# A change to a kernel

A Trainium2 kernel in raw Bass. Each change is traced through the code before it is run; then its result is given, and at the end why.

## The inputs

From the reference program:

~~~python
kernel_name = 'mk_conv_seq_d2_conv_nchw512_54bc01'
~~~

The reference program's inputs, by name, type and shape:

~~~text
x: float32 [8, 512, 32, 32]
L0_conv_norm_w: float32 [512]
L0_conv_norm_b: float32 [512]
L0_conv_qkv_w: float32 [1536, 512]
L0_conv_qkv_b: float32 [1536]
L0_conv_proj_w: float32 [512, 512]
L0_conv_proj_b: float32 [512]
L1_conv_norm_w: float32 [512]
L1_conv_norm_b: float32 [512]
L1_conv_proj_w: float32 [1536, 512]
L1_conv_proj_b: float32 [1536]
L1_conv_out_w: float32 [512, 512]
L1_conv_out_b: float32 [512]
~~~

## The kernel

This version passes the check below. Parts that the changes do not touch are left out, as marked.

~~~python
from contextlib import ExitStack
import numpy as np
import concourse.bass as bass
from concourse import mybir
F32 = mybir.dt.float32
F32R = mybir.dt.float32r
I32 = mybir.dt.int32
ALU = mybir.AluOpType
ACT = mybir.ActivationFunctionType
AX = mybir.AxisListType
P = 128
B = 8
LAYERS = 2
C = 512
T = 1024
H = 8
D = C // H
KT = C // P
HALF = 512
NT = T // P
TILES = H * NT
PASSES = LAYERS * B
GROUP = 2 * P
GROUPS = TILES // 2
BLK = T // P
PAIRS = H // 2
PT_STEPS = 2 * NT
NORM_GROUPS = 32
EPS = 1e-5
SCALE = 1.0 / np.sqrt(D)
# ... lines 31 to 39 stand in the diff
        base = [(nc.sbuf_base + 63) // 64 * 64]
        def sb(name, shape, dt, at=None):
            size = int(np.prod(shape[1:])) * 4
            where = base[0] if at is None else at
# ... lines 44 to 51 left out
        wp_hi = sb("wp_hi", [P, KT, C], F32R)
        wp_at = base[0]
        wp_lo = sb("wp_lo", [P, KT, C], F32R)
        wp_raw = sb("wp_raw", [P, KT, C], F32, at=wp_at)
        pt_hi = sb("pt_hi", [P, 2, BLK, GROUP], F32R)
        pt_lo = sb("pt_lo", [P, 2, BLK, GROUP], F32R)
        wv_raw = [sb(f"wv_raw{s}", [P, C], F32) for s in range(2)]
# ... lines 59 to 71 left out
        v_raw = sb("v_raw", [P, BLK, C], F32)
        v_st = [sb(f"v_st{s}", [P, BLK, 2 * D], F32R) for s in range(2)]
        attn = sb("attn", [P, T], F32)
        o_part = [sb(f"o_part{s}", [P, GROUP], F32) for s in range(2)]
        a_hi = sb("a_hi", [P, PAIRS, T], F32R)
        a_lo = sb("a_lo", [P, PAIRS, T], F32R)
# ... lines 78 to 81 left out
        bqk_sb = sb("bqk_sb", [P, LAYERS * H], F32)
        bqk_sc = sb("bqk_sc", [P, LAYERS * H], F32)
# ... lines 84 to 98 left out
        rstd_bits = sb("rstd_bits", [P, KT], I32)
        rstd = rstd_bits[:, :].bitcast(F32)
        norm_a = sb("norm_a", [P, KT], F32)
# ... lines 102 to 109 stand in the diff
        ps_g = ctx.enter_context(nc.psum_tensor("ps_g", [P, HALF], F32))
        s_bank = [ps_s[:, n // 2, (n % 2) * HALF:(n % 2 + 1) * HALF] for n in range(4)]
        t_bank = [ps_t[:, n, :] for n in range(2)]
        o_bank, g_bank = ps_o[:, :], ps_g[:, :]
        stat_bank = t_bank[1]
        out_bank = s_bank + t_bank + [g_bank, o_bank]
        qk_bank = {0: s_bank[0:2], 1: s_bank[2:4]}
        v_bank = 2 * (t_bank + [g_bank, o_bank])
# ... lines 118 to 123 left out
        stacked = [sem(f"stacked{s}") for s in range(2)]
# ... lines 125 to 132 left out
        wp_ready = sem("wp_ready")
# ... lines 134 to 138 left out
        qk_evac = sem("qk_evac")
# ... lines 140 to 142 left out
        v_evac = sem("v_evac")
        v_hi_done = sem("v_hi_done")
        v_ready = sem("v_ready")
        scores_ready = sem("scores_ready")
        min_ready = sem("min_ready")
        exp_ready = sem("exp_ready")
# ... lines 149 to 151 left out
        hi_ready = sem("hi_ready")
        lo_ready = sem("lo_ready")
        pv_done = sem("pv_done")
# ... lines 155 to 157 left out
        a_ready = sem("a_ready")
        proj_acc = sem("proj_acc")
# ... lines 160 to 168 left out
        def next_pass(i):
            return within(i + 1 - (i + 1) // PASSES, 0, PASSES - 1)
        def lo_at(n, half):
            return 2 * n + half + 1 + LO_CREDIT
        def sum_at(g):
            return g + 1 + SUM_CREDIT
        def a_at(pair, k):
            return 4 * pair + k + 1 + SPLIT_CREDIT
        def pv_at(g):
            return g + 1 + PV_CREDIT
# ... lines 179 to 185 stand in the diff
        block = ctx.enter_context(nc.Block())
        @block.sync
        def _(sp):
# ... lines 189 to 197 left out
            def stack(hd, s):
                sp.wait_ge(qk_split, 2 * hd + 2)
                for swapped, straight in ((hi_sw, hi_st), (lo_sw, lo_st)):
                    sp.dma_start(f32(swapped[s][D:P, :]), f32(straight[s][0:D, :])).then_inc(stacked[s], 16)
                    sp.dma_start(f32(swapped[s][0:D, 0:HALF]), f32(straight[s][D:P, 0:HALF])).then_inc(stacked[s], 16)
            def load_res(i, o, done):
                with sp.If(i < B):
                    sp.dma_start(stage[o][:, :], x[within(i, 0, B - 1), o * P:(o + 1) * P, :]).then_inc(done, 16)
                with sp.Else():
                    sp.dma_start(stage[o][:, :], mid[within(i - B, 0, B - 1), o * P:(o + 1) * P, :]).then_inc(done, 16)
# ... lines 208 to 222 left out
            with sp.Fori(0, PASSES) as i:
                layer = i // B
                nxt = within(i + 1 - (i + 1) // PASSES, 0, PASSES - 1)
                next_layer = within(nxt // B, 0, LAYERS - 1)
                hd0 = H * i
                sp.wait_ge(qk_acc, 2 * hd0 + 2)
                load_wqk(layer * H + 2, 0)
                stack(hd0, 0)
                with sp.Fori(0, PAIRS - 1) as p:
                    for e in range(2):
                        hh = 2 * p + e
                        wait_alone(sp, qk_acc, 2 * (hd0 + hh + 2))
                        if e == 0:
                            load_wqk(within(layer * H + hh + 3, 0, LAYERS * H - 1), 1)
                        else:
                            with sp.If(p < PAIRS - 2):
                                load_wqk(within(layer * H + hh + 3, 0, LAYERS * H - 1), 0)
                            with sp.Else():
                                load_wqk(next_layer * H, 0)
                        stack(hd0 + hh + 1, 1 - e)
                wait_alone(sp, qk_acc, 2 * (hd0 + H))
                with sp.If(nxt < B):
                    load_x(x, within(nxt, 0, B - 1))
                with sp.Else():
                    load_x(mid, within(nxt - B, 0, B - 1))
                load_wqk(next_layer * H + 1, 1)
                stack(hd0 + H - 1, 1)
# ... lines 250 to 255 left out
                wait_alone(sp, transposed, 2 * TILES * (i + 1))
                load_res(i, 0, res_loaded_p)
                load_res(i, 1, res_loaded_p)
                with sp.If(i < PASSES - 1):
# ... lines 260 to 266 stand in the diff
                    with sp.Else():
                        sp.dma_start(out[within(i - B, 0, B - 1), o * P:(o + 1) * P, :], stage[o][:, :]).then_inc(out_stored, 16)
                with sp.If(i < B):
                    with sp.If(i > B - 2):
                        load_wp(1)
            sp.wait_ge(out_stored, stored_before(PASSES))
        @block.gpsimd
        def _(pool):
            def split_wqk(hd, s, pair):
                wait_alone(pool, wqk_loaded[s], 16 * (pair + 1))
                nc.gpsimd.tensor_scalar(wqk_hi[s][:, :, :], wqk_raw[s][:, :, :], 1.0, 1.0, ALU.mult, ALU.mult).then_inc(wqk_hi_done, 1)
                pool.wait_ge(wqk_hi_done, hd + 1)
                nc.gpsimd.tensor_tensor(wqk_lo[s][:, :, :], wqk_raw[s][:, :, :], f32(wqk_hi[s][:, :, :]),
                                        ALU.subtract).then_inc(wqk_ready, 1)
            def split_wv(seq, k):
                wait_alone(pool, wv_loaded[k % 2], 16 * (2 * seq + k // 2 + 1))
                nc.gpsimd.tensor_scalar(wv_hi[:, k, :], wv_raw[k % 2][:, :], 1.0, 1.0, ALU.mult, ALU.mult).then_inc(wv_hi_done, 1)
                wv_low(seq, k)
            def wv_low(seq, k):
                pool.wait_ge(wv_hi_done, KT * seq + k + 1)
                nc.gpsimd.tensor_tensor(wv_lo[:, k, :], wv_raw[k % 2][:, :], f32(wv_hi[:, k, :]),
                                        ALU.subtract).then_inc(wv_ready, 1)
            def split_wp(layer, k):
# ... lines 290 to 292 left out
                nc.gpsimd.tensor_tensor(wp_lo[:, k, :], wp_raw[:, k, :], f32(wp_hi[:, k, :]),
                                        ALU.subtract).then_inc(wp_ready, 1)
            def split_qk(hd, s, half):
                cols = slice(half * HALF, (half + 1) * HALF)
                wait_alone(pool, qk_evac, 2 * hd + half + 1)
                nc.gpsimd.tensor_scalar(hi_st[s][:, cols], qk[:, cols], 1.0, 1.0, ALU.mult, ALU.mult).then_inc(qk_hi_done, 1)
                pool.wait_ge(qk_hi_done, 2 * hd + half + 1)
                nc.gpsimd.tensor_tensor(lo_st[s][:, cols], qk[:, cols], f32(hi_st[s][:, cols]),
                                        ALU.subtract).then_inc(qk_split, 1)
            def v_low(hd, hh, s):
                pool.wait_ge(v_hi_done, hd + 1)
                nc.gpsimd.tensor_tensor(v_st[s][:, :, D:2 * D], v_raw[:, :, bass.ds(hh * D, D)],
                                        f32(v_st[s][:, :, 0:D]), ALU.subtract).then_inc(v_ready, 1)
            def normalise(n, m):
                wait_alone(pool, rcp_ready, n + 1)
                nc.gpsimd.tensor_scalar(probs[m % 2][:, :], probs[m % 2][:, :], row_rcp[:, m % 4:m % 4 + 1], 1.0,
                                        ALU.mult, ALU.mult).then_inc(probs_ready, 1)
            def x_normalise(seq, c):
                if c == 0:
                    wait_alone(pool, chain, CHAIN * (seq + 1))
                nc.gpsimd.tensor_scalar(x_raw[:, c, :], x_raw[:, c, :], norm_a[:, c:c + 1], norm_b[:, c:c + 1],
                                        ALU.mult, ALU.add).then_inc(xn_f32, 1)
            nc.gpsimd.memset(scratch[:, 4:6], 0.0).then_inc(a_ready, SPLIT_CREDIT)
            nc.gpsimd.memset(scratch[:, 6:8], 0.0).then_inc(out_stored, STORE_CREDIT)
            split_wqk(0, 0, 0)
# ... lines 318 to 323 left out
            split_wqk(1, 1, 0)
            def attn_split(pair, p, k):
                cols = slice(k * GROUP, (k + 1) * GROUP)
                src = attn[:, cols].rearrange("p (o t) -> p o t", o=1)
                hi, lo = a_hi[:, bass.ds(p, 1), cols], a_lo[:, bass.ds(p, 1), cols]
# ... lines 329 to 366 stand in the diff
                split_qk(hd0, 0, 1)
                split_wqk(hd0 + 2, 0, PAIRS * i + 1)
                with pool.If(i - B * (i // B) < 1):
                    for k in range(KT):
                        split_wp(i // B, k)
# ... lines 372 to 381 stand in the diff
                if before:
                    act.wait_ge(qk_split, 2 * hd + half - 1)
                wait_alone(act, qk_acc, 2 * hd + half + 1)
                nc.scalar.activation(qk[:, half * HALF:(half + 1) * HALF], bank, ACT.Identity,
                                     bias=bqk_sc[:, bass.ds(col, 1)], scale=qk_scale[:, :]).then_inc(qk_evac, 1)
            def v_high(hd, hh, s, groups):
                if groups is not None:
                    act.wait_ge(pv_done, pv_at(groups - 1))
                nc.scalar.copy(v_st[s][:, :, 0:D], v_raw[:, :, bass.ds(hh * D, D)]).then_inc(v_hi_done, 1)
            def exponential(n, m, old):
                act.wait_ge(min_ready, n + 1)
                if old is not None:
                    act.wait_ge(transposed, old)
                nc.scalar.activation(probs[m % 2][:, :], ps_s[:, m % 2, :], ACT.Exp, bias=row_min[:, m % 4:m % 4 + 1],
                                     scale=-1.0, accum_out=row_sum[:, m % 4:m % 4 + 1]).then_inc(exp_ready, 1)
            def high_part(n, m, half):
                act.wait_ge(transposed, 2 * n + half + 1)
                nc.scalar.copy(pt_hi[:, m // 2 % 2, 4 * half:4 * half + 4, (m % 2) * P:(m % 2 + 1) * P],
                               ps_t[:, half, :].rearrange("p (b t) -> p b t", b=4)).then_inc(hi_ready, 1)
            def other_half(g, k):
                src, dst = (slice(D, P), slice(0, D)) if k < 4 else (slice(0, D), slice(D, P))
                act.wait_ge(pv_done, pv_at(g))
                nc.scalar.copy(o_part[k % 2][dst, :], ps_o[src, 0:GROUP]).then_inc(part_ready, 1)
            def x_high(seq, c):
                act.wait_ge(xn_f32, KT * seq + c + 1)
                nc.scalar.copy(xn_hi[:, c, :], x_raw[:, c, :]).then_inc(xn_hi_done, 1)
            def wv_high(seq, k):
                wait_alone(act, wv_loaded[k % 2], 16 * (2 * seq + k // 2 + 1))
                nc.scalar.copy(wv_hi[:, k, :], wv_raw[k % 2][:, :]).then_inc(wv_hi_done, 1)
            def attn_high(pair, p, k):
                cols = slice(k * GROUP, (k + 1) * GROUP)
                act.wait_ge(attn_ready, sum_at(8 * pair + 4 + k))
                nc.scalar.copy(a_hi[:, bass.ds(p, 1), cols],
                               attn[:, cols].rearrange("p (o t) -> p o t", o=1)).then_inc(a_hi_done, 1)
# ... lines 416 to 424 left out
            x_normalise_first(3)
            act.wait_ge(xn_f32, 4)
            nc.scalar.copy(xn_hi[:, 2, :], x_raw[:, 2, :]).then_inc(xn_hi_done, 1)
# ... lines 428 to 468 stand in the diff
                evac_qk(hd0, col, 0, qk_bank[0][0], False)
                evac_qk(hd0, col, 1, qk_bank[0][1], False)
                evac_qk(hd0 + 1, col + 1, 0, qk_bank[1][0], True)
                evac_qk(hd0 + 1, col + 1, 1, qk_bank[1][1], True)
# ... lines 473 to 483 stand in the diff
                dve.wait_ge(scores_ready, n + 1)
                nc.vector.tensor_reduce(row_min[:, m % 4:m % 4 + 1], ps_s[:, m % 2, :], AX.X, ALU.min).then_inc(min_ready, 1)
            def reciprocal(n, m):
                dve.wait_ge(exp_ready, n + 1)
                nc.vector.reciprocal(row_rcp[:, m % 4:m % 4 + 1], row_sum[:, m % 4:m % 4 + 1]).then_inc(rcp_ready, 1)
            def low_part(n, m, half):
                dve.wait_ge(hi_ready, 2 * n + half + 1)
                place = (slice(None), m // 2 % 2, slice(4 * half, 4 * half + 4), slice((m % 2) * P, (m % 2 + 1) * P))
                nc.vector.tensor_tensor(pt_lo[place], ps_t[:, half, :].rearrange("p (b t) -> p b t", b=4),
                                        f32(pt_hi[place]), ALU.subtract).then_inc(lo_ready, 1)
            def add_halves(pair, lay, p, k):
                rows = slice(0, D) if k < 4 else slice(D, P)
                cols = slice((k % 4) * GROUP, (k % 4 + 1) * GROUP)
                dve.wait_ge(part_ready, 8 * pair + k + 1)
                if k < 4:
                    dve.wait_ge(a_ready, a_at(pair - 1, k))
                nc.vector.scalar_tensor_tensor(out=attn[rows, cols], in0=ps_o[rows, 0:GROUP],
                                               scalar=bv_sb[rows, bass.ds(lay * KT + p, 1)], in1=o_part[k % 2][rows, :],
                                               op0=ALU.add, op1=ALU.add).then_inc(attn_ready, 1)
            def half_stats(seq, c):
                dve.wait_ge(x_loaded[c], 16 * (seq + 1))
                nc.vector.bn_stats(bn_part[:, c, 0:6], x_raw[:, c, 0:HALF])
                nc.vector.bn_stats(bn_part[:, c, 6:12], x_raw[:, c, HALF:T]).then_inc(half_stat_ready, 1)
            def channel_stats(seq, c):
                wait_alone(dve, half_stat_ready, KT * seq + c + 1)
                nc.vector.bn_aggr(bn[:, c, :], bn_part[:, c, :]).then_inc(stat_ready, 1)
# ... lines 510 to 512 left out
            def group_spread(seq):
                dve.wait_ge(stat_sum, 2 * seq + 1)
                link(nc.vector.tensor_copy(gmean[:, :], stat_bank[:, 0:KT]), seq, 1)
                link(nc.vector.tensor_tensor(work[:, :], bn[:, :, 0], gmean[:, :], ALU.subtract), seq, 2)
                link(nc.vector.tensor_tensor(work[:, :], work[:, :], work[:, :], ALU.mult), seq, 3)
                link(nc.vector.tensor_tensor(spread[:, :], work[:, :], bn[:, :, 1], ALU.add), seq, 4)
            def norm_coefs(seq, lay):
# ... lines 520 to 531 left out
                link(nc.vector.tensor_tensor(norm_a[:, :], rstd, nw_sb[:, bass.ds(lay * KT, KT)], ALU.mult), seq, 18)
                link(nc.vector.tensor_tensor(work[:, :], gmean[:, :], norm_a[:, :], ALU.mult), seq, 19)
                nc.vector.tensor_tensor(norm_b[:, :], nb_sb[:, bass.ds(lay * KT, KT)], work[:, :],
# ... lines 535 to 538 left out
                                        ALU.subtract).then_inc(xn_ready, 1)
            def evac_v(i, b):
                dve.wait_ge(v_acc, 8 * i + b + 1)
# ... lines 542 to 548 stand in the diff
                                               op0=ALU.add, op1=ALU.add).then_inc(out_ready, 1)
            nc.vector.memset(scratch[:, 0:1], 0.0).then_inc(lo_ready, LO_CREDIT)
            nc.vector.memset(scratch[:, 1:2], 0.0).then_inc(attn_ready, SUM_CREDIT)
            nc.vector.memset(scratch[:, 2:3], 0.0).then_inc(out_ready, OUT_CREDIT)
            nc.vector.memset(scratch[:, 3:4], 0.0).then_inc(pv_done, PV_CREDIT)
            nc.vector.memset(qk_scale[0:D, :], -SCALE)
            nc.vector.memset(qk_scale[D:P, :], 1.0).then_inc(setup_done, 1)
            for c in range(KT):
                half_stats(0, c)
                if c > 0:
                    channel_stats(0, c - 1)
            channel_stats(0, KT - 1)
            group_spread(0)
            dve.wait_ge(const_loaded, 16 * 3)
            norm_coefs(0, 0)
            for c in range(KT):
                x_low(0, c)
# ... lines 566 to 616 stand in the diff
            def mac(bank, stat, mov, n, first, last):
                hi_lo = ((0, 0), (0, 1), (1, 0))[n % 3]
                return nc.tensor.matmul(bank, stat[hi_lo[0]](n // 3), mov[hi_lo[1]](n // 3), start=first, stop=last)
            def qk_part(half, bank, s, lo, hi):
                stat = (lambda k: wqk_hi[s][:, k, :], lambda k: wqk_lo[s][:, k, :])
                mov = tuple((lambda k, xn=xn: xn[:, k, half * HALF:(half + 1) * HALF]) for xn in (xn_hi, xn_lo))
                for n in range(lo, hi):
                    mm = mac(bank, stat, mov, n, n == 0, n == 3 * KT - 1)
                if hi == 3 * KT:
                    mm.then_inc(qk_acc, 1)
            def values(b, lo=0, hi=3 * KT):
                stat = tuple((lambda k, xn=xn: xn[:, k, b * P:(b + 1) * P]) for xn in (xn_hi, xn_lo))
                mov = (lambda k: wv_hi[:, k, :], lambda k: wv_lo[:, k, :])
                for n in range(lo, hi):
                    mm = mac(v_bank[b], stat, mov, n, n == 0, n == 3 * KT - 1)
                if hi == 3 * KT:
                    mm.then_inc(v_acc, 1)
            def project(q, lo, hi):
                o, half = q // 2, q % 2
                stat = tuple((lambda k, w=w: w[:, k, o * P:(o + 1) * P]) for w in (wp_hi, wp_lo))
                mov = tuple((lambda k, a=a: a[:, k, half * HALF:(half + 1) * HALF]) for a in (a_hi, a_lo))
                for n in range(lo, hi):
                    mm = mac(out_bank[q], stat, mov, n, n == 0, n == 3 * KT - 1)
                if hi == 3 * KT:
                    mm.then_inc(proj_acc, 1)
            def scores(m, s):
                tile = slice((m % NT) * P, (m % NT + 1) * P)
# ... lines 644 to 650 left out
                mm.then_inc(scores_ready, 1)
            def transpose(n, m):
                pe.wait_ge(probs_ready, n + 1)
                for half in range(2):
                    pe.wait_ge(lo_ready, lo_at(n - 1, half))
                    for b in range(4):
                        mm = nc.tensor.transpose(ps_t[:, half, b * P:(b + 1) * P],
                                                 probs[m % 2][:, (4 * half + b) * P:(4 * half + b + 1) * P], ident)
                    mm.then_inc(transposed, 1)
            def weigh(tile, g, hd, k, lo, hi):
                if lo == 0:
                    pe.wait_ge(attn_ready, sum_at(g - 1))
                    pe.wait_ge(v_ready, hd + 1)
                    pe.wait_ge(lo_ready, lo_at(tile + 2 * k + 1, 1))
                for b in range(lo, hi):
                    v = v_st[k // 4][:, b, :]
                    nc.tensor.matmul(ps_o[:, 0:GROUP], v, pt_hi[:, k % 2, b, :], start=(b == 0), stop=False)
                    mm = nc.tensor.matmul(ps_o[:, 0:GROUP], v, pt_lo[:, k % 2, b, :], start=False, stop=(b == BLK - 1))
                if hi == BLK:
                    mm.then_inc(pv_done, 1)
# ... lines 671 to 675 left out
            def average_spreads(seq):
                pe.wait_ge(chain, CHAIN * seq + 4)
                group_average(seq, spread[:, :], slice(KT, 2 * KT))
# ... lines 679 to 730 stand in the diff
                for half in range(2):
                    pe.wait_ge(out_ready, out_at(i - 1, half))
                    for k in range(KT):
                        if half == 0:
                            pe.wait_ge(xn_ready, KT * i + k + 1)
                        qk_part(half, qk_bank[0][half], 0, 3 * k, 3 * k + 3)
                for b in range(4):
                    pe.wait_ge(out_ready, out_at(i - 1, 4 + b))
                    for k in range(KT):
                        if b == 0:
                            pe.wait_ge(wv_ready, KT * i + k + 1)
                        values(b, 3 * k, 3 * k + 3)
                pe.wait_ge(wqk_ready, hd0 + 2)
                for half in range(2):
                    qk_part(half, qk_bank[1][half], 1, 0, 3 * KT)
                pe.wait_ge(stacked[0], 64 * (4 * i + 1))
                scores(0, 0)
                for b in (4, 5):
                    pe.wait_ge(v_evac, 8 * i + b - 3)
# ... lines 750 to 764 stand in the diff
                    project(q, 0, 9)
                weigh(TILES * i + PT_STEPS * (PAIRS - 1), GROUPS * (i + 1) - 1, H * i + H - 1, 7, 0, BLK)
                wait_alone(pe, lo_ready, lo_at(TILES * (i + 1) - 1, 1))
                average_means(i + 1)
                project(3, 0, 9)
# ... lines 770 to 781 stand in the diff
    def both(name0, name1):
        return np.stack([np.asarray(inputs["L0_conv_" + name0]), np.asarray(inputs["L1_conv_" + name1])])
    def columns(a):
        return np.ascontiguousarray(a.reshape(-1, P).T)
    qkv = both("qkv_w", "proj_w").reshape(LAYERS, H, 3, D, C)
    qkv_b = both("qkv_b", "proj_b").reshape(LAYERS, H, 3, D)
    proj = both("proj_w", "out_w")
    group = np.zeros((P, P), np.float32)
    per = C // NORM_GROUPS
    for g in range(P // per):
        group[g * per:(g + 1) * per, g * per:(g + 1) * per] = 1.0 / per
    wqk = qkv[:, :, 0:2].reshape(LAYERS * H, P, KT, P).transpose(0, 3, 2, 1)
    arrays = {
        "x": np.asarray(inputs["x"]).reshape(B, C, T),
        "wqk": wqk,
        "wv": qkv[:, :, 2].reshape(LAYERS, C, KT, P).transpose(0, 2, 3, 1),
        "wp": proj.reshape(LAYERS, C, KT, P).transpose(0, 2, 3, 1),
        "bqk": columns(qkv_b[:, :, 0:2].reshape(LAYERS, H * P)),
        "bv": columns(qkv_b[:, :, 2].reshape(LAYERS, C)),
# ... lines 801 to 809 left out
    out = nc.dram_tensor("out", (B, C, T), F32, kind="ExternalOutput").ap()
    build(nc, *args, out)
    r = run_bass_kernel_spmd(nc, [{"in_" + n: a for n, a in arrays.items()}], core_ids=[0])
    return r.results[0]["out"].reshape(B, C, 32, 32)
~~~

## The check

Each version is built for the chip and then run in the instruction-level simulator with its race detector on. The run must end, and the outputs must be finite and agree with the reference within bounds. A version can fail by a data race, a semaphore race, a deadlock, NaN or inf, wrong values, a read of memory that it has not written, or a refusal by the build. The simulator fills memory that was never written with NaN and refuses most reads of bytes that still belong to an earlier tile.

## Change 1, to the kernel above

~~~diff
--- before.py
+++ after.py
@@ -31,9 +31,9 @@
 RSQRT_SEED = 0x5F3759DF
 LO_CREDIT, SUM_CREDIT, SPLIT_CREDIT, OUT_CREDIT, PV_CREDIT, STORE_CREDIT = 2, 1, 4, 8, 1, 1
 CHAIN = 20
-LATER_QK_N = [3] * 12 + [2, 2, 2, 6]
-LATER_QK = [sum(LATER_QK_N[m // 4 * 4:m]) for m in range(PT_STEPS)]
-FILL_FROM = [1, 2, 3, 4, 6, 8, 10, 12, 14]
+OUT_ORDER = [0, 1, 2, 3, 4, 6, 7, 5]
+QK_PER_STEP = 3
+FILL_FROM = [3, 4, 5, 6, 8, 9, 10, 12, 14]
 def build(nc, x, wqk, wv, wp, bqk, bv, bo, nw, nb, consts, out):
     mid = nc.dram_tensor("layer0_out", (B, C, T), F32, kind="Internal").ap()
     with ExitStack() as ctx:
@@ -102,8 +102,8 @@
         norm_b = sb("norm_b", [P, KT], F32)
         scratch = sb("scratch", [P, 8], F32)
         assert base[0] <= nc.sbuf_usable_end, (base[0], nc.sbuf_usable_end)
-        wv_hi = pt_hi[:, :, :, :].rearrange("p a b c -> p (a b c)")[:, 0:KT * C].rearrange("p (k n) -> p k n", k=KT)
-        wv_lo = pt_lo[:, :, :, :].rearrange("p a b c -> p (a b c)")[:, 0:KT * C].rearrange("p (k n) -> p k n", k=KT)
+        wv_hi = pt_hi[:, :, :, :].rearrange("p a b c -> p (a b c)")[:, KT * C:2 * KT * C].rearrange("p (k n) -> p k n", k=KT)
+        wv_lo = pt_lo[:, :, :, :].rearrange("p a b c -> p (a b c)")[:, KT * C:2 * KT * C].rearrange("p (k n) -> p k n", k=KT)
         ps_s = ctx.enter_context(nc.psum_tensor("ps_s", [P, 2, T], F32))
         ps_t = ctx.enter_context(nc.psum_tensor("ps_t", [P, 2, HALF], F32))
         ps_o = ctx.enter_context(nc.psum_tensor("ps_o", [P, HALF], F32))
@@ -179,7 +179,7 @@
         def stored_before(i):
             return 64 * i + STORE_CREDIT
         def out_at(i, q):
-            return 8 * i + q + 1 + OUT_CREDIT
+            return 8 * i + OUT_ORDER.index(q) + 1 + OUT_CREDIT
         def wait_alone(eng, semaphore, value):
             eng.wait_ge(semaphore, value)
             eng.sem_inc(waits_passed, 1)
@@ -260,7 +260,7 @@
                     for k in range(2, KT):
                         sp.wait_ge(wv_ready, KT * (i + 1) + k - 1)
                         load_wv(next_layer, k)
-                for o in range(KT):
+                for o in (0, 1, 3, 2):
                     wait_alone(sp, out_ready, out_at(i, 2 * o + 1))
                     with sp.If(i < B):
                         sp.dma_start(mid[within(i, 0, B - 1), o * P:(o + 1) * P, :], stage[o][:, :]).then_inc(out_stored, 16)
@@ -329,38 +329,30 @@
                 pool.wait_ge(attn_ready, sum_at(8 * pair + 4 + k))
                 pool.wait_ge(a_hi_done, 4 * pair + k + 1)
                 nc.gpsimd.tensor_tensor(lo, src, f32(hi), ALU.subtract).then_inc(a_ready, 1)
-            def pair_steps(i, p, last):
+            def step(i, p, m, last):
                 pair = PAIRS * i + p
                 tile = TILES * i + PT_STEPS * p
-                for e in range(2):
-                    hh = 2 * p + e
-                    hd = H * i + hh
-                    for j in range(NT):
-                        m = NT * e + j
-                        if j == 1 and not (last and e == 1):
-                            split_qk(hd + 1, 1 - e, 1)
-                        if j == 3 and not (last and e == 1):
-                            v_low(hd + 1, hh + 1, 1 - e)
-                        if e == 1 and j in (5, 7):
-                            attn_split(pair, p, (j - 5) // 2)
-                        if j == 4 + e and not (last and e == 1):
-                            split_wqk(hd + 3, 1 - e, pair + 1 + e)
-                        if j == 6 and not last:
-                            pool.wait_ge(scores_ready, tile + NT * (e + 1))
-                            split_qk(hd + 2, e, 0)
-                        if not (last and m + 2 >= PT_STEPS):
-                            normalise(tile + m + 2, m + 2)
-                attn_split(pair, p, 2)
-                attn_split(pair, p, 3)
-                if last:
-                    with pool.If(i < PASSES - 1):
-                        pool.wait_ge(pv_done, pv_at(8 * pair + 7))
-                        for k in range(2):
-                            wv_low(i + 1, k)
-                        for c in range(KT):
-                            x_normalise(i + 1, c)
-                        for k in range(2, KT):
-                            wv_low(i + 1, k)
+                hd = H * i + 2 * p
+                if m == 2:
+                    split_qk(hd + 1, 1, 1)
+                if m == 4:
+                    v_low(hd + 1, 2 * p + 1, 1)
+                if m == 6 and not last:
+                    pool.wait_ge(scores_ready, tile + NT)
+                    split_qk(hd + 2, 0, 0)
+                if m == 8:
+                    split_wqk(hd + 3, 1, pair + 1)
+                if m == 10 and not last:
+                    split_qk(hd + 2, 0, 1)
+                if m == 12 and not last:
+                    v_low(hd + 2, 2 * p + 2, 0)
+                if m == 14:
+                    attn_split(pair, p, 0)
+                    if not last:
+                        pool.wait_ge(scores_ready, tile + PT_STEPS)
+                        split_qk(hd + 3, 1, 0)
+                if not (last and m + 2 >= PT_STEPS):
+                    normalise(tile + m + 2, m + 2)
             with pool.Fori(0, PASSES) as i:
                 hd0 = H * i
                 split_qk(hd0, 0, 0)
@@ -372,10 +364,32 @@
                 split_qk(hd0 + 1, 1, 0)
                 normalise(TILES * i, 0)
                 normalise(TILES * i + 1, 1)
+                for m in range(2):
+                    step(i, 0, m, False)
                 v_low(hd0, 0, 0)
                 with pool.Fori(0, PAIRS - 1) as p:
-                    pair_steps(i, p, False)
-                pair_steps(i, PAIRS - 1, True)
+                    pair = PAIRS * i + p
+                    for m in range(2, PT_STEPS):
+                        step(i, p, m, False)
+                    attn_split(pair, p, 1)
+                    split_wqk(H * i + 2 * p + 4, 0, pair + 2)
+                    for m in range(2):
+                        step(i, p + 1, m, False)
+                    attn_split(pair, p, 2)
+                    attn_split(pair, p, 3)
+                pair = PAIRS * i + PAIRS - 1
+                for m in range(2, PT_STEPS):
+                    step(i, PAIRS - 1, m, True)
+                for k in range(1, 4):
+                    attn_split(pair, PAIRS - 1, k)
+                with pool.If(i < PASSES - 1):
+                    pool.wait_ge(pv_done, pv_at(8 * pair + 7))
+                    for k in range(2):
+                        wv_low(i + 1, k)
+                    for c in range(KT):
+                        x_normalise(i + 1, c)
+                    for k in range(2, KT):
+                        wv_low(i + 1, k)
         @block.scalar
         def _(act):
             def evac_qk(hd, col, half, bank, before):
@@ -428,41 +442,27 @@
             act.wait_ge(xn_f32_first, 2)
             nc.scalar.copy(xn_hi[:, 3, :], x_raw[:, 3, :]).then_inc(xn_hi_done, 1)
             act.wait_ge(setup_done, 2)
-            def pair_steps(i, p, last):
+            def step(i, p, m, last):
                 pair = PAIRS * i + p
                 tile = TILES * i + PT_STEPS * p
                 col = (i // B) * H
-                for e in range(2):
-                    hh = 2 * p + e
-                    hd = H * i + hh
-                    for j in range(NT):
-                        m = NT * e + j
-                        if not last and m >= 4 and m % 2 == 0:
-                            other_half(8 * pair + m // 2 - 2, m // 2 - 2)
-                        more = not (last and m + 2 >= PT_STEPS)
-                        if j == 2 and not (last and e == 1):
-                            v_high(hd + 1, hh + 1, 1 - e, 4 * hd)
-                        high_part(tile + m, m, 0)
-                        high_part(tile + m, m, 1)
-                        if m == PT_STEPS - 1 or last and m >= 3 and m % 2 == 1:
-                            other_half(8 * pair + (m - 3) // 2, (m - 3) // 2)
-                        if more:
-                            exponential(tile + m + 2, m + 2, 2 * (tile + m) + 2)
-                        if j in (3, 7) and not last:
-                            evac_qk(hd + 2, col + hh + 2, j // 4, g_bank, True)
-                        if e == 1 and j in (4, 6):
-                            attn_high(pair, p, (j - 4) // 2)
-                attn_high(pair, p, 2)
-                other_half(8 * pair + 7, 7)
-                attn_high(pair, p, 3)
-                if last:
-                    with act.If(i < PASSES - 1):
-                        for k in range(2):
-                            wv_high(i + 1, k)
-                        for c in range(KT):
-                            x_high(i + 1, c)
-                        for k in range(2, KT):
-                            wv_high(i + 1, k)
+                hd = H * i + 2 * p
+                if m >= 4 and m % 2 == 0:
+                    other_half(8 * pair + m // 2 - 2, m // 2 - 2)
+                if m in (6, 10) and not last:
+                    evac_qk(hd + 2, col + 2 * p + 2, (m - 6) // 4, g_bank, True)
+                if m == 14 and not last:
+                    evac_qk(hd + 3, col + 2 * p + 3, 0, g_bank, True)
+                high_part(tile + m, m, 0)
+                high_part(tile + m, m, 1)
+                if not (last and m + 2 >= PT_STEPS):
+                    exponential(tile + m + 2, m + 2, 2 * (tile + m) + 2)
+                if m == 3:
+                    v_high(hd + 1, 2 * p + 1, 1, 8 * pair)
+                if m == 11 and not last:
+                    v_high(hd + 2, 2 * p + 2, 0, 8 * pair + 4)
+                if m in (13, 15):
+                    attn_high(pair, p, (m - 13) // 2)
             with act.Fori(0, PASSES) as i:
                 hd0 = H * i
                 col = (i // B) * H
@@ -473,11 +473,35 @@
                 act.wait_ge(out_stored, stored_before(i))
                 exponential(TILES * i, 0, None)
                 exponential(TILES * i + 1, 1, None)
+                for m in range(2):
+                    step(i, 0, m, False)
                 act.wait_ge(v_evac, 8 * i + 8)
                 v_high(hd0, 0, 0, None)
                 with act.Fori(0, PAIRS - 1) as p:
-                    pair_steps(i, p, False)
-                pair_steps(i, PAIRS - 1, True)
+                    pair = PAIRS * i + p
+                    for m in range(2, PT_STEPS):
+                        step(i, p, m, False)
+                    other_half(8 * pair + 6, 6)
+                    for m in range(2):
+                        step(i, p + 1, m, False)
+                    other_half(8 * pair + 7, 7)
+                    attn_high(pair, p, 2)
+                    evac_qk(H * i + 2 * p + 3, col + 2 * p + 3, 1, g_bank, True)
+                    attn_high(pair, p, 3)
+                pair = PAIRS * i + PAIRS - 1
+                for m in range(2, PT_STEPS):
+                    step(i, PAIRS - 1, m, True)
+                other_half(8 * pair + 6, 6)
+                attn_high(pair, PAIRS - 1, 2)
+                other_half(8 * pair + 7, 7)
+                attn_high(pair, PAIRS - 1, 3)
+                with act.If(i < PASSES - 1):
+                    for k in range(2):
+                        wv_high(i + 1, k)
+                    for c in range(KT):
+                        x_high(i + 1, c)
+                    for k in range(2, KT):
+                        wv_high(i + 1, k)
         @block.vector
         def _(dve):
             def smallest(n, m):
@@ -542,7 +566,7 @@
                 nc.vector.tensor_copy(v_raw[:, b, :], v_bank[b]).then_inc(v_evac, 1)
             def output(i, lay, q):
                 o, cols = q // 2, slice((q % 2) * HALF, (q % 2 + 1) * HALF)
-                dve.wait_ge(proj_acc, 8 * i + q + 1)
+                dve.wait_ge(proj_acc, 8 * i + OUT_ORDER.index(q) + 1)
                 dve.wait_ge(res_loaded_p if o < 2 else res_loaded, 32 * (i + 1))
                 nc.vector.scalar_tensor_tensor(out=stage[o][:, cols], in0=out_bank[q],
                                                scalar=bo_sb[:, bass.ds(lay * KT + o, 1)], in1=stage[o][:, cols],
@@ -566,51 +590,67 @@
             dve.wait_ge(bias_loaded, 16 * 3)
             dve.wait_ge(setup_done, 1)
             nc.vector.tensor_scalar(bqk_sc[:, :], bqk_sb[:, :], qk_scale[:, :], None, ALU.mult).then_inc(setup_done, 1)
-            def pair_steps(i, lay, p, last):
+            def step(i, lay, p, m, last):
                 pair = PAIRS * i + p
                 tile = TILES * i + PT_STEPS * p
-                for m in range(PT_STEPS):
-                    if not last and m >= 4 and m % 2 == 0:
-                        add_halves(pair, lay, p, m // 2 - 2)
-                    more = not (last and m + 2 >= PT_STEPS)
-                    if more:
-                        smallest(tile + m + 2, m + 2)
-                    if more and m % 2 == 1:
-                        reciprocal(tile + m + 1, m + 1)
-                    low_part(tile + m, m, 0)
-                    low_part(tile + m, m, 1)
-                    if more and m % 2 == 1:
-                        reciprocal(tile + m + 2, m + 2)
-                    if m == PT_STEPS - 1 or last and m >= 3 and m % 2 == 1:
-                        add_halves(pair, lay, p, (m - 3) // 2)
-                    if last and m == PT_STEPS - 2:
-                        half_stats(i + 1, 0)
-                if last:
-                    for c in range(1, KT):
-                        half_stats(i + 1, c)
-                        channel_stats(i + 1, c - 1)
-                    channel_stats(i + 1, KT - 1)
-                    group_spread(i + 1)
-                add_halves(pair, lay, p, 7)
+                more = not (last and m + 2 >= PT_STEPS)
+                if more:
+                    smallest(tile + m + 2, m + 2)
+                if m >= 4 and m % 2 == 0:
+                    add_halves(pair, lay, p, m // 2 - 2)
+                if more and m % 2 == 1 and not last:
+                    reciprocal(tile + m + 1, m + 1)
+                low_part(tile + m, m, 0)
+                low_part(tile + m, m, 1)
+                if more and last:
+                    reciprocal(tile + m + 2, m + 2)
             with dve.Fori(0, PASSES) as i:
                 lay = i // B
                 for b in range(4):
                     evac_v(i, b)
-                for m in range(2):
-                    smallest(TILES * i + m, m)
-                    evac_v(i, 4 + 2 * m)
-                    reciprocal(TILES * i + m, m)
-                    evac_v(i, 5 + 2 * m)
+                smallest(TILES * i, 0)
+                evac_v(i, 4)
+                reciprocal(TILES * i, 0)
+                evac_v(i, 5)
+                smallest(TILES * i + 1, 1)
+                evac_v(i, 6)
+                reciprocal(TILES * i + 1, 1)
+                step(i, lay, 0, 0, False)
+                evac_v(i, 7)
+                step(i, lay, 0, 1, False)
                 with dve.Fori(0, PAIRS - 1) as p:
-                    pair_steps(i, lay, p, False)
-                pair_steps(i, lay, PAIRS - 1, True)
+                    pair = PAIRS * i + p
+                    tile = TILES * i + PT_STEPS * p
+                    for m in range(2, PT_STEPS):
+                        if m % 2 == 0:
+                            reciprocal(tile + m + 1, m + 1)
+                        step(i, lay, p, m, False)
+                    reciprocal(tile + PT_STEPS + 1, PT_STEPS + 1)
+                    add_halves(pair, lay, p, 6)
+                    for m in range(2):
+                        step(i, lay, p + 1, m, False)
+                    add_halves(pair, lay, p, 7)
+                tile = TILES * i + PT_STEPS * (PAIRS - 1)
+                pair = PAIRS * i + PAIRS - 1
+                reciprocal(tile + 3, 3)
+                for m in range(2, PT_STEPS):
+                    step(i, lay, PAIRS - 1, m, True)
+                    if m == PT_STEPS - 2:
+                        half_stats(i + 1, 0)
+                add_halves(pair, lay, PAIRS - 1, 6)
+                for c in range(1, KT):
+                    half_stats(i + 1, c)
+                    channel_stats(i + 1, c - 1)
+                channel_stats(i + 1, KT - 1)
+                group_spread(i + 1)
+                add_halves(pair, lay, PAIRS - 1, 7)
                 norm_coefs(i + 1, within(next_pass(i) // B, 0, LAYERS - 1))
                 for q in range(3):
                     output(i, lay, q)
                 with dve.If(i < PASSES - 1):
                     for c in range(KT):
                         x_low(i + 1, c)
-                for q in range(3, 8):
+                for q in OUT_ORDER[3:]:
                     output(i, lay, q)
         @block.tensor
         def _(pe):
@@ -679,52 +719,51 @@
             pe.wait_ge(const_loaded, 16 * 3)
             average_means(0)
             average_spreads(0)
-            def later_qk(i, m, hd, e, j):
-                if m == 0:
+            def later_qk(i, p, r):
+                e, j = r // NT, r % NT
+                hd = H * i + 2 * p + e
+                if r == 0:
                     pe.wait_ge(v_evac, 8 * i + 8)
                 if j == 0:
                     pe.wait_ge(wqk_ready, hd + 3)
                 if j % 4 == 0:
                     pe.wait_ge(qk_evac, 2 * (hd + 2) + j // 4)
-                qk_part(j // 4, g_bank, e, LATER_QK[m], LATER_QK[m] + LATER_QK_N[m])
-            def pair_steps(i, p, last):
-                pair = PAIRS * i + p
+                lo = j % 4 * QK_PER_STEP
+                qk_part(j // 4, g_bank, e, lo, lo + QK_PER_STEP)
+            def later_scores(i, p, m):
+                s = m // NT % 2
+                if m % NT == 0:
+                    pe.wait_ge(stacked[s], 64 * (4 * i + p + m // NT))
+                pe.wait_ge(exp_ready, TILES * i + PT_STEPS * p + m - 1)
+                scores(m, s)
+            def weigh_half(i, p, k, half):
+                weigh(TILES * i + PT_STEPS * p, 8 * (PAIRS * i + p) + k, H * i + 2 * p + k // 4, k,
+                      4 * half, 4 * half + 4)
+            def step(i, p, m):
+                if m % 2 == 0:
+                    later_scores(i, p, m + 2)
+                    later_scores(i, p, m + 3)
+                transpose(TILES * i + PT_STEPS * p + m, m)
+            def last_step(i, m):
+                p = PAIRS - 1
                 tile = TILES * i + PT_STEPS * p
-                for e in range(2):
-                    hh = 2 * p + e
-                    hd = H * i + hh
-                    for j in range(NT):
-                        m = NT * e + j
-                        if not (last and m + 2 >= PT_STEPS):
-                            if m % 2 == 0:
-                                s = (m + 2) // NT % 2
-                                if j == NT - 2:
-                                    pe.wait_ge(stacked[s], 64 * (4 * i + p + 1 + e))
-                                pe.wait_ge(exp_ready, tile + m + 1)
-                                scores(m + 2, s)
-                                pe.wait_ge(exp_ready, tile + m + 2)
-                                scores(m + 3, s)
-                        elif m == PT_STEPS - 2:
-                            pe.wait_ge(exp_ready, tile + m + 1)
-                            project(0, 0, 3)
-                        else:
-                            project(0, 3, 6)
-                        if last and m == FILL_FROM[0]:
-                            pe.wait_ge(wp_ready, KT * (i // B + 1))
-                            pe.wait_ge(qk_evac, 2 * H * (i + 1))
-                            pe.wait_ge(a_ready, a_at(PAIRS * i + 1, 3))
-                        if last and m == FILL_FROM[6]:
-                            pe.wait_ge(a_ready, a_at(PAIRS * i + 2, 3))
-                        if last and m in FILL_FROM:
-                            project(6, FILL_FROM.index(m), FILL_FROM.index(m) + 1)
-                        transpose(tile + m, m)
-                        if not last and m < PT_STEPS - 1:
-                            later_qk(i, m, hd, e, j)
-                        if m >= 2:
-                            k = (m - 2) // 2
-                            weigh(tile, 8 * pair + k, H * i + 2 * p + k // 4, k, 4 * (m % 2), 4 * (m % 2) + 4)
-                        if not last and m == PT_STEPS - 1:
-                            later_qk(i, m, hd, e, j)
+                if m + 2 < PT_STEPS:
+                    later_scores(i, p, m + 2)
+                elif m == PT_STEPS - 2:
+                    pe.wait_ge(exp_ready, tile + m + 1)
+                    project(0, 0, 3)
+                else:
+                    project(0, 3, 6)
+                if m == FILL_FROM[0]:
+                    pe.wait_ge(wp_ready, KT * (i // B + 1))
+                    pe.wait_ge(qk_evac, 2 * H * (i + 1))
+                    pe.wait_ge(a_ready, a_at(PAIRS * i + 1, 3))
+                if m == FILL_FROM[6]:
+                    pe.wait_ge(a_ready, a_at(PAIRS * i + 2, 3))
+                if m in FILL_FROM:
+                    project(6, FILL_FROM.index(m), FILL_FROM.index(m) + 1)
+                transpose(tile + m, m)
+                weigh_half(i, p, (m - 2) // 2, m % 2)
             with pe.Fori(0, PASSES) as i:
                 hd0 = H * i
                 pe.wait_ge(wqk_ready, hd0 + 1)
@@ -750,15 +789,23 @@
                     values(b)
                 pe.wait_ge(qk_evac, 2 * hd0 + 4)
                 scores(1, 0)
-                for b in (6, 7):
-                    pe.wait_ge(v_evac, 8 * i + b - 3)
-                    values(b)
+                pe.wait_ge(v_evac, 8 * i + 3)
+                values(6)
                 wait_alone(pe, v_evac, 8 * i + 6)
+                step(i, 0, 0)
+                values(7)
+                step(i, 0, 1)
                 with pe.Fori(0, PAIRS - 1) as p:
-                    pair_steps(i, p, False)
-                    pair = PAIRS * i + p
-                    weigh(TILES * i + PT_STEPS * p, 8 * pair + 7, H * i + 2 * p + 1, 7, 0, BLK)
-                pair_steps(i, PAIRS - 1, True)
+                    for m in range(2, PT_STEPS):
+                        step(i, p, m)
+                        later_qk(i, p, m - 2)
+                        weigh_half(i, p, (m - 2) // 2, m % 2)
+                    for m in range(2):
+                        step(i, p + 1, m)
+                        later_qk(i, p, PT_STEPS - 2 + m)
+                        weigh_half(i, p, 7, m)
+                for m in range(2, PT_STEPS):
+                    last_step(i, m)
                 pe.wait_ge(exp_ready, TILES * (i + 1))
                 project(0, 6, 9)
                 for q in (1, 2):
@@ -770,12 +817,11 @@
                 average_spreads(i + 1)
                 project(4, 0, 9)
                 pe.wait_ge(a_ready, a_at(PAIRS * i + 3, 3))
-                for q in range(5):
+                for q in (0, 1, 2, 3, 4, 6):
                     project(q, 9, 12)
+                project(7, 0, 12)
                 pe.wait_ge(chain, CHAIN * (i + 2))
                 project(5, 0, 12)
-                project(6, 9, 12)
-                project(7, 0, 12)
 def kernel(**inputs):
     import concourse.bacc as bacc
     from concourse.bass_utils import run_bass_kernel_spmd
~~~

### Trace

1. The hunks, in diff order.
 - Constants: `LATER_QK*` replaced by `QK_PER_STEP = 3`; new `OUT_ORDER`; `FILL_FROM` starts at 3.
 - `wv_hi`/`wv_lo` move to columns 2048:4096 of `pt_hi`/`pt_lo`.
 - `out_at`, the `proj_acc` wait and the store order `(0, 1, 3, 2)` follow `OUT_ORDER`.
 - GpSimd, ScalarE, VectorE, TensorE: `pair_steps` becomes `step`, and tiles 0 and 1 of a pair run in the preamble or in the tail of the previous pair.
 - TensorE: `values(7)` falls between steps 0 and 1; group 7 runs in the next pair's steps 0 and 1; `project(7)` precedes `project(5)`.

2. `wv` alias. `pt_hi` has 2*8*256 = 4096 elements per partition, so 2048:4096 is exactly slot 1, in bounds. `high_part` uses slot `m // 2 % 2`: tiles 0 and 1 write slot 0, tile 2 the first of slot 1. Can tile 2 overwrite `wv` before `values(7)` reads it? `high_part` waits on `transposed` of tile 2, issued after `values(7)`. The Trainium skill's TensorE page says MATMULs complete in program order, so that increment proves `values(7)` done. `low_part` follows `hi_ready`.

3. Pass end: the last weigh, k=7, reads slot `k % 2` = 1, now the `wv` home. ScalarE reaches `wv_high` only after `other_half(8 * pair + 7, 7)`, which waits `pv_at(8*pair+7)`; GpSimd has `pool.wait_ge(pv_done, pv_at(8 * pair + 7))` before `wv_low`. Both close it. Within a pair, tile 4 reuses slot 0 after group 0 ran at m=2,3; the next pair's tile 0 follows group 6 (m=14,15), and its tile 2 follows `weigh_half(i, p, 7, 1)`.

4. Preamble banks. `v_bank` is t0,t1,g,o twice, so b=4,5 use the transpose banks, 6 is g, 7 is o. `wait_alone(pe, v_evac, 8 * i + 6)` frees t0 and t1 before the transposes and covers o's b=3. `values(6)` waits 8i+3, the evacuation of b=2 from g.

5. Preamble deadlock? VectorE runs evac 6, reciprocal 1, step 0, evac 7, step 1. Step 0 needs scores 2 (exp 0 done) and `hi_ready` of tile 0, both from TensorE's step 0, which precedes `values(7)`. TensorE's transpose 1 needs tile 0's `lo_ready`, given before evac 7. ScalarE waits `v_evac` 8 only after its step 1; tile 2's exponential is in its step 0, so `reciprocal(2)` in VectorE's step 1 is fed. No cycle.

6. Reciprocal order, pair 0: 2 in step 1, 3 before step 2, 4 in step 3, ..., 15 before step 14, 16 in step 15, 17 after the loop. Next pair: 2 in its step 1, 3 before m=2. Last pair: `reciprocal(tile + 3, 3)`, then m=2..13 give 4..15. Each `n` occurs once and ascending, matching `rcp_ready`. GpSimd's `normalise` for tile 3 in the tail waits VectorE past `add_halves(...,7)`; that needs `other_half` 7, after `weigh_half(7,1)`, after transpose 1, whose tile was normalised at GpSimd's m=15. It closes.

7. Later heads in `g_bank`. Head hd+2 half 0 is r=0..3 at m=2..5; ScalarE evacuates at m=6 before `high_part`; r=4 at m=6 waits `qk_evac` 2(hd+2)+1. Half 1 ends at m=9, evacuated at m=10; r=8 waits 2(hd+3). Head hd+3 half 0 ends at m=13, evacuated at m=14; r=12 at m=14 waits it. Half 1 ends at the next step 1; its evacuation is in ScalarE's tail, and the next pair's r=0 waits for it. ScalarE's m=6 `other_half` needs group 1, complete at m=5. `QK_PER_STEP` covers 4*3 = 12 products.

8. Is `qk` overwritten before it is split? `evac_qk(hd+2, 0)` waits `qk_split` 2hd+3, head hd+1 half 0; half 1 waits 2hd+4, given at GpSimd's m=2. For hd+3, 2hd+5 and 2hd+6 come at m=6 and 10. `hi_st[0]` is rewritten after `scores_ready` tile+8 (TensorE step 4), `hi_st[1]` after tile+16 (step 12). Scores 8 at step 6 wait `stacked[1]` 64(4i+p+1); score 16 at step 14 waits `stacked[0]` 64(4i+p+2); with four DMAs of 16 per head these are heads 2p+1 and 2p+2, split by m=2 and m=10.

9. Weights: `split_wqk` order stays hd0+2 in the preamble, then hd+3 at m=8, 2p+4 in the tail. The tail's load waits `qk_acc` for head 2p+2, done at m=9. The last pair's m=8 gives H(i+1)+1, so a pass still splits eight. `v_high` for slot 0 at m=11 waits groups 0..3, done at m=9; slot 1 at m=3 waits the previous group 7, done at step 1.

10. Attention chain. `weigh` k starts at m=2k+2 and waits addition k-1, at VectorE's same m after `smallest`, whose scores TensorE has already issued. ScalarE's `other_half` k-1 is also at that m and needs group k-1, done at 2k+1. Middle trip k=4: m=10, addition 3 at m=10, group 3 done at m=9. In the tail, addition 6 precedes step 0 and releases `weigh_half(7,0)`. `attn_high` 0 and 1 at m=13,15 follow additions 4 and 5 (m=12,14). The next pair's addition 0 at m=4 waits `a_ready`, given at GpSimd's m=14; columns 2 and 3 are released in the tail, before m=8.

11. Last pair: scores 2 and 3 are in the tail's step 0; `last_step` issues 4..15 at m=2..13, each behind its `exp_ready`. `project(6)` begins at m=3 after `qk_evac` 2H(i+1); n=6..8 begins at m=10 after pair 2's split wait. `project(0)` at m=14 waits exp 14, which read the same PSUM half.

12. Does `project(7)` collide with readers of `ps_o`? It follows `a_at(PAIRS*i+3, 3)`; that split waits `attn_ready` from addition 7 and `a_hi_done`, so both readers finished. `project(5)` keeps its chain wait because `stat_bank` is t1.

13. Output order: `proj_acc` rises for 0,1,2,3,4,6,7,5, as in `OUT_ORDER`, and VectorE consumes the same order. Stores o=3 wait index 6 (q6 is 5), o=2 waits index 7. Next-pass `out_at(i-1, 4+b)` maps banks 5,6,7 to 7,5,6; at i=0 the largest is 8, met by the credit of 8. Loads into `stage[2]` and `stage[3]` are left out.

14. No new operand kind appears: GpSimd still touches SBUF only, and the added ScalarE and VectorE PSUM reads are old helpers. Dynamic indices peak at 2p+3 = 7 and col 15.

15. Weighing: no fault found. The riskiest access is `wv_high` into slot 1 against the final weigh, closed by `other_half(8 * pair + 7, 7)` and its `pv_done` wait. The remaining doubt is in the omitted stage loads and aliases. Forecast: the version passes.

Verdict before the run: it passes the check (chance of passing: 85 in 100).

### Result

The version passed the check. It also gave the right result on a Trainium2 chip.

## Why change 1 passed

A near version failed with a data race:

~~~text
RaceCondition: Single-core race (core 0)
WRITE(pt_hi_52) without proper synchronization with prior op READ(pt_hi_52) which is PE instruction #169, but this WRITE is only synchronized with PE instructions through #162.
Prior Instruction I-3208 :  PE Matmult out=[dt.float32@ps_o_set:[[512, 128], [1, 512]]] in=[dt.float32r@pt_hi_52_set:[[4096, 128], [1, 512]], dt.float32r@xn_lo_63_set+896:[[4096, 128], [1, 128]]] start_tensor_calc=False stop_tensor_calc=False tile_size=(128, 128) tile_position=(0, 0) 
[cut]
~~~

From that version to this one:

~~~diff
--- before.py
+++ after.py
@@ -103,6 +103,6 @@
         scratch = sb("scratch", [P, 8], F32)
         assert base[0] <= nc.sbuf_usable_end, (base[0], nc.sbuf_usable_end)
-        wv_hi = pt_hi[:, :, :, :].rearrange("p a b c -> p (a b c)")[:, 0:KT * C].rearrange("p (k n) -> p k n", k=KT)
-        wv_lo = pt_lo[:, :, :, :].rearrange("p a b c -> p (a b c)")[:, 0:KT * C].rearrange("p (k n) -> p k n", k=KT)
+        wv_hi = pt_hi[:, :, :, :].rearrange("p a b c -> p (a b c)")[:, KT * C:2 * KT * C].rearrange("p (k n) -> p k n", k=KT)
+        wv_lo = pt_lo[:, :, :, :].rearrange("p a b c -> p (a b c)")[:, KT * C:2 * KT * C].rearrange("p (k n) -> p k n", k=KT)
         ps_s = ctx.enter_context(nc.psum_tensor("ps_s", [P, 2, T], F32))
         ps_t = ctx.enter_context(nc.psum_tensor("ps_t", [P, 2, HALF], F32))
~~~

The easiest place to break was the home of the V weights. The change issues `step(i, 0, 0)` before `values(7)`, so tile 0 is transposed while one block of values still has to read `wv_hi` and `wv_lo`. ScalarE's `high_part` writes slot `m // 2 % 2` of `pt_hi` after waiting only on `transposed`; for tile 0 that is slot 0.

In the near version the weights lay at `[:, 0:KT * C]`, which is slot 0. The message shows a write to `pt_hi` not ordered with an earlier matmul that reads `pt_hi` as a 512-wide operand, with `xn_lo` at offset 896, and writes `ps_o`. Offset 896 is 7 × 128, so the reader is `values(7)`. The writer is not named; it is likely `high_part` of tile 0, whose `transposed` wait covers only PE work before `values(7)`.

Here `[:, KT * C:2 * KT * C]` is elements 2048 to 4095, slot 1. Its first writer is tile 2, transposed after `values(7)`; the Trainium skill's TensorE page says matmuls complete in program order, so that wait covers the read. At the pass end, `other_half(8 * pair + 7, 7)` and the GpSimd wait on `pv_done` protect the new home from the last weigh. The rule comes from the message and the code.

The trace in hindsight. The forecast was right. Step 2 decided it: it placed the weights in slot 1, found tile 2 as the first writer, and ordered it after `values(7)`. Step 3 closed the other end.

Step 10's "needs group k-1, done at 2k+1" holds: `other_half` k-1 at m = 2k+2 needs group k-1, which is weighed at m = 2k and 2k+1; its general wording "`weigh` k starts at m=2k+2" also holds. 

Step 13 left the loads into `stage[2]` and `stage[3]` open, and step 15 repeated it with the aliases; these rested on omitted lines, and the pass settles them for the simulator, the chip's right result for that run.

To carry over. When work is moved ahead of the last reader of an aliased buffer, find which slot the moved work writes first and whether the semaphore its writer waits on is raised after that reader.
